# A change to a kernel

A Trainium2 kernel in raw Bass. Each change is traced through the code before it is run; then its result is given, and at the end why.

## The inputs

From the reference program:

~~~python
kernel_name = 'mk_gnn_ffn_d1_gnn_r8_880d69'
~~~

The reference program's inputs, by name, type and shape:

~~~text
x: float32 [1250, 512]
src: int32 [20000]
dst: int32 [20000]
L0_gnn_W1: float32 [512, 512]
L0_gnn_b1: float32 [512]
L0_gnn_W2: float32 [512, 512]
L0_gnn_b2: float32 [512]
L0_ffn_router_w: float32 [8, 512]
L0_ffn_router_b: float32 [8]
L0_ffn_fc1_w: float32 [8, 2048, 512]
L0_ffn_fc1_b: float32 [8, 2048]
L0_ffn_fc2_w: float32 [8, 512, 1024]
L0_ffn_fc2_b: float32 [8, 512]
~~~

## The kernel

This version passes the check below. Parts that the changes do not touch are left out, as marked.

~~~python
from contextlib import ExitStack
import concourse.bass as bass
from concourse import mybir
F32 = mybir.dt.float32
F32R = mybir.dt.float32r
BF16 = mybir.dt.bfloat16
FP8 = mybir.dt.float8e4
FP16 = mybir.dt.float16
I32 = mybir.dt.int32
ALU = mybir.AluOpType
ACT = mybir.ActivationFunctionType
AX = mybir.AxisListType
P = 128
N = 1250
D = 512
EDGES = 20000
NT = -(-N // P)
NP = NT * P
TAIL = N - (NT - 1) * P
EG = 4
GE = -(-EDGES // (EG * P))
ET = EG * GE
KD = D // P
EX = 8
TOP = 2
HID = 1024
CH = 6
PARTS_AT = (1, 3, 4, 6, 7, 8, 9)
ACT_CHUNKS = (1, 3, 2, 4, 5)
CW = KD * D
MAXT = (TOP * N + (P - 1) * EX + EX) // P
META = 4
ROW = D + META
EPS = 1e-5
NO_NODE = 4095
def build(nc, x, src, dst, W1, b1, W2, b2, rw, rb, wall, fc1b, fc2b, out):
    rows_dram = nc.dram_tensor("expert_rows", ((MAXT + 1) * P, ROW), F32).ap()
    with ExitStack() as ctx:
        def sb(name, shape, dt, c=ctx):
            return c.enter_context(nc.sbuf_tensor(name, shape, dt))
        def sem(name):
            return ctx.enter_context(nc.semaphore(name))
        ps = ctx.enter_context(nc.psum_tensor("ps", [P, 8, 512], F32))
        ident = sb("ident", [P, P], F32)
        xres = sb("xres", [P, NT, D], F32)
        gstart = sb("gstart", [1, EX + 1], I32)
        with nc.sbuf_tensor("raw", [P, CH, CW], F32) as raw:
            pass
        raw_in = [sem(f"raw_in{c}") for c in range(CH)]
        scattered = sem("scattered")
        out_stored = sem("out_stored")
        graph_block(nc, ctx, locals())
        expert_block(nc, ctx, locals())
def graph_block(nc, outer, env):
    x, src, dst, W1, b1, W2, b2, rw, rb, wall, fc2b, out = (env[k] for k in (
        "x", "src", "dst", "W1", "b1", "W2", "b2", "rw", "rb", "wall", "fc2b", "out"))
    ident, xres, raw, gstart, ps = (env[k] for k in ("ident", "xres", "raw", "gstart", "ps"))
    raw_in, scattered, out_stored, rows_dram = (env[k] for k in ("raw_in", "scattered", "out_stored", "rows_dram"))
    with ExitStack() as ctx:
        def sb(name, shape, dt):
            return ctx.enter_context(nc.sbuf_tensor(name, shape, dt))
        def sem(name):
            return ctx.enter_context(nc.semaphore(name))
        with (nc.sbuf_tensor("hot_d", [P, ET, P], BF16) as hot_d,
              nc.sbuf_tensor("flags", [P, NT * ET], BF16) as flags):
            pass
        with (nc.sbuf_tensor("hhi", [P, NT, D], F32R) as hhi,
              nc.sbuf_tensor("hlo", [P, NT, D], F32R) as hlo,
              nc.sbuf_tensor("dis_bc", [P, NP], F32) as dis_bc):
# ... lines 70 to 72 left out
        with nc.sbuf_tensor("CTx", [P, NT, NP], F32) as CTx:
            pass
        CT = sb("CT", [P, NT, NP], F32R)
        CTlo = sb("CTlo", [P, NT, NP], FP8)
        h = sb("h", [P, NT, D], F32)
        with (nc.sbuf_tensor("hot_s", [P, EG, NP], BF16) as hot_s,
              nc.sbuf_tensor("eyez", [P, 2 * NP], BF16) as eyez,
              nc.sbuf_tensor("iota", [P, NP], FP16) as iota,
              nc.sbuf_tensor("src_i", [P, ET], I32) as src_i,
              nc.sbuf_tensor("dst_i", [P, ET], I32) as dst_i):
            pass
        with nc.sbuf_tensor("ranges_row", [1, 2 * NP], F32) as spare:
            pass
        with nc.sbuf_tensor("h1T", [P, KD, NP], F32) as h1T:
            pass
        rows = sb("rows", [P, NT, ROW], F32)
        xn1 = rows[:, :, 0:D]
        blank = sb("blank", [P, ROW], F32)
        wts = sb("wts", [P, TOP, NT], F32)
        slots = sb("slots", [P, TOP, NT], I32)
        token = sb("token", [P, NT], F32)
        Wg = sb("Wg", [P, KD, D], F32)
        xn = sb("xn", [P, 2, D], F32)
        xnT = sb("xnT", [P, 2, KD, P], F32)
        b2_bc = sb("b2_bc", [P, D], F32)
# ... lines 98 to 113 left out
        t4 = sb("t4", [P, 4, NT], F32)
        ones_b = sb("ones_b", [P, P], BF16)
        ones_f = sb("ones_f", [P, P], F32)
        below = sb("below", [P, P], BF16)
        lg = sb("lg", [P, NT, EX], F32)
        valid = sb("valid", [P, NT], F32)
        iota_e = sb("iota_e", [P, NT, EX], F32)
        sc8 = sb("sc8", [P, 2, NT, EX], F32)
        top = sb("top", [P, TOP, NT, EX], F32)
        mx = sb("mx", [P, 6, NT], F32)
# ... lines 124 to 138 left out
        zero_out = sem("zero_out")
        pool_made = sem("pool_made")
# ... lines 141 to 146 left out
        xn_made = sem("xn_made")
# ... lines 148 to 174 left out
        lg_ps = sem("lg_ps")
        mem_made = sem("mem_made")
        rank_ps = sem("rank_ps")
        slots_made = sem("slots_made")
        cw_made = sem("cw_made")
        cwT_ps = sem("cwT_ps")
        cwT_made = sem("cwT_made")
        eb_ps = sem("eb_ps")
        GROUPS = [(0, 512), (512, 1024), (1024, NP)]
        bank = lambda i: ps[:, i, :]
# ... lines 185 to 187 left out
        def _(sp):
            sp.dma_start(dst_i[:, :], dst).then_inc(edges_in, 16)
            sp.dma_start(src_i[:, :], src).then_inc(edges_in, 16)
            xt = x[0:(NT - 1) * P, :].rearrange("(t p) d -> p t d", p=P)
            for i in range(3):
                sp.dma_start(xres[:, 3 * i:3 * i + 3, :], xt[:, 3 * i:3 * i + 3, :]).then_inc(x_in[i], 16)
            sp.dma_start(Wg[:, :, :], W1.rearrange("(k p) n -> p k n", p=P)).then_inc(w1_in, 16)
            sp.wait_ge(pool_made, 1)
            sp.dma_start(xres[0:TAIL, NT - 1, :], x[(NT - 1) * P:N, :]).then_inc(x_in[3], 16)
            sp.dma_start(b1c[:, :], b1).then_inc(consts_in, 16)
            sp.dma_start(rwT[:, :, :], rw.rearrange("(k p) e -> p k e", p=P)).then_inc(consts_in, 16)
            sp.dma_start(rb_bc[:, :], rb.partition_broadcast(P)).then_inc(consts_in, 16)
            sp.dma_start(b2_bc[:, :], b2.partition_broadcast(P)).then_inc(consts_in, 16)
            sp.wait_ge(pool_made, 18)
            for g in range(MAXT + 1):
                sp.dma_start(rows_dram[g * P:(g + 1) * P, :], blank[:, :]).then_inc(zero_out, 16)
            sp.dma_start(out[N:N + P, :], blank[:, 0:D]).then_inc(out_stored, 16)
            sp.wait_ge(h_ps, NT)
            sp.dma_start(Wg[:, :, :], W2.rearrange("(k p) n -> p k n", p=P)).then_inc(w2_in, 16)
            sp.wait_ge(hhi_made, NT)
            sp.wait_ge(hlo_made, NT)
            sp.dma_start(fc2b_sb, fc2b).then_inc(fc2b_in, 16)
            sp.wait_ge(agg2_ps, NT)
            for c in range(CH):
                sp.dma_start(raw[:, c, :], wall[c, :, :]).then_inc(raw_in[c], 16)
            for t in range(NT):
                n = P if t < NT - 1 else TAIL
                sp.wait_ge(agg2_out, NT + t + 1)
                sp.dma_start(out[t * P:t * P + n, :], xres[0:n, t, :]).then_inc(out_stored, 16)
        @block.gpsimd
        def _(pool):
            made = 0
            def step(ins):
                nonlocal made
                made += 1
                ins.then_inc(pool_made, 1)
                pool.wait_ge(pool_made, made)
            step(pool.memset(xres[:, NT - 1, :], 0.0))
            step(pool.memset(eyez[:, :], 0.0))
            mid = eyez[:, NP - P:NP]
            step(pool.affine_select(out=mid, in_=mid, compare_op=ALU.not_equal, fill=1.0, base=0,
                                    pattern=[[-1, P]], channel_multiplier=1))
            step(pool.memset(ident[:, :], 0.0))
            step(pool.affine_select(out=ident[:, :], in_=ident[:, :], compare_op=ALU.not_equal, fill=1.0,
                                    base=0, pattern=[[-1, P]], channel_multiplier=1))
            step(pool.memset(ones_b[:, :], 1.0))
            step(pool.iota(iota[:, :], pattern=[[1, NP]], base=1, channel_multiplier=0,
                           allow_small_or_imprecise_dtypes=True))
            step(pool.iota(spare[0:1, 0:GE], pattern=[[1, GE]], base=1, channel_multiplier=0,
                           allow_small_or_imprecise_dtypes=True))
            step(pool.iota(spare[0:1, GE:2 * GE], pattern=[[-1, GE]], base=GE, channel_multiplier=0,
                           allow_small_or_imprecise_dtypes=True))
            step(pool.memset(ones_f[:, :], 1.0))
            step(pool.affine_select(out=below[:, :], in_=ones_b[:, :], compare_op=ALU.is_gt, fill=0.0,
                                    base=0, pattern=[[1, P]], channel_multiplier=-1))
            step(pool.memset(valid[:, :], 1.0))
            step(pool.affine_select(out=valid[:, :], in_=valid[:, :], compare_op=ALU.is_gt, fill=0.0,
                                    base=N, pattern=[[-P, NT]], channel_multiplier=-1))
            step(pool.iota(iota_e[:, :, :], pattern=[[0, NT], [1, EX]], base=-EX, channel_multiplier=0,
                           allow_small_or_imprecise_dtypes=True))
            step(pool.iota(thr[:, :, :], pattern=[[0, EX], [P, NT]], base=0, channel_multiplier=0,
                           allow_small_or_imprecise_dtypes=True))
            step(pool.memset(blank[:, :], 0.0))
            step(pool.iota(blank[:, D:D + 1], pattern=[[0, 1]], base=N, channel_multiplier=1,
                           allow_small_or_imprecise_dtypes=True))
            step(pool.iota(token[:, :], pattern=[[P, NT]], base=0, channel_multiplier=1,
                           allow_small_or_imprecise_dtypes=True))
            for n in range(3 * NT):
                b, q = n // 3, n % 3
                m = min(4, NT - 4 * q)
                pool.wait_ge(ct_copied, n + 1)
                pool.wait_ge(ct_made, n + 1)
                pool.tensor_tensor(CTlo[:, 4 * q:4 * q + m, b * P:(b + 1) * P],
                                   xn[:, n % 2, 0:m * P].rearrange("p (k n) -> p k n", k=m),
                                   CT[:, 4 * q:4 * q + m, b * P:(b + 1) * P], ALU.subtract, saturate=False)\
                    .then_inc(ctlo_made, 1)
            pool.wait_ge(zero_out, 16 * (MAXT + 1))
            pool.wait_ge(slots_made, 1)
            for t in range(NT):
                n = P if t < NT - 1 else TAIL
                for k in range(TOP):
                    pool.indirect_dma_start(
                        rows_dram, bass.IndirectOffsetOnAxis(slots[0:n, k, t:t + 1], 0),
                        rows[0:n, t, :], None).then_inc(scattered, 16)
            pool.wait_ge(scattered, 16 * NT * TOP)
        @block.tensor
        def _(pe):
            pe.wait_ge(flags_made, 1)
# ... lines 276 to 280 left out
            def either(large, products):
                with pe.If(large != 0):
                    pe.wait_ge(whole_made, NT)
                    products(CTx, lambda part: part.bitcast(F32))
                with pe.Else():
                    products(CT, lambda part: part)
            def transposes(t, of, to):
                for k in range(KD):
                    tr = pe.transpose(to[:, k * P:(k + 1) * P], of[:, k * P:(k + 1) * P], ident[:, :])
                return tr
# ... lines 291 to 422 left out
            for t in range(NT):
                mm = pe.matmul(bank(5)[:, 0:EX], ones_b[:, :], mem_b[:, t, :], start=(t == 0),
                               stop=(t == NT - 1))
            mm.then_inc(rank_ps, 1)
            pe.wait_ge(fc2b_in, 16)
            pe.wait_ge(cw_made, 1)
            for t in range(NT + 2):
                if t < NT:
# ... lines 431 to 442 left out
            def root(n, to, of):
                act.wait_ge(var_made, n)
                act.activation(to, of, ACT.Sqrt).then_inc(root_made, 1)
# ... lines 446 to 513 left out
        def _(v):
            done = 0
            def link(ins):
                nonlocal done
                done += 1
                ins.then_inc(dve, 1)
                v.wait_ge(dve, done)
# ... lines 521 to 535 left out
            def stats(t):
                link(v.bn_stats(stat[:, :], xres[:, t, :]))
                link(v.bn_aggr(mv[:, t, :], stat[:, :]))
            def hot_d_part(i):
                a, b = ET * i // len(PARTS_AT), ET * (i + 1) // len(PARTS_AT)
                v.tensor_tensor(hot_d[:, a:b, :], iota[:, 0:P].unsqueeze(1).to_broadcast([P, b - a, P]),
                                dst_f[:, a:b].unsqueeze(2).to_broadcast([P, b - a, P]), ALU.is_equal)\
                 .then_inc(hot_d_made, 1)
# ... lines 544 to 547 left out
            def groups_used():
                v.wait_ge(flags_summed, 1)
                v.wait_ge(pool_made, 9)
                link(v.tensor_reduce(used, flat[0:1, 0:NT * ET].rearrange("p (b i j) -> p b i j", j=EG, b=NT),
                                     AX.X, ALU.max))
# ... lines 553 to 624 left out
            for t in range(NT):
                v.wait_ge(hhi_made, t + 1)
                v.scalar_tensor_tensor(hlo[:, t, :], h[:, t, :], dis[:, t:t + 1], hhi[:, t, :],
                                       ALU.mult, ALU.subtract).then_inc(hlo_made, 1)
            v.wait_ge(disbc_made, 1)
            n = 0
            for lo, hi in GROUPS:
                for j in range(KD):
                    v.wait_ge(agg1_ps, n + 1)
# ... lines 634 to 646 left out
            for m in range(NT):
# ... lines 648 to 657 left out
                v.tensor_scalar(xn1[:, m, :], xres[:, m, :], mv[:, m, 0:1], rs[:, m:m + 1],
                                ALU.subtract, ALU.mult).then_inc(xn_made, 1)
            v.wait_ge(lg_ps, NT)
            v.wait_ge(pool_made, 18)
            bc = lambda a: a.unsqueeze(2).to_broadcast([P, NT, EX])
            link(v.tensor_tensor(lg[:, :, :], bank(1)[:, 0:NT * EX].rearrange("p (t e) -> p t e", t=NT),
                                 rb_bc[:, :].unsqueeze(1).to_broadcast([P, NT, EX]), ALU.add))
            for k in range(TOP):
# ... lines 666 to 668 left out
                link(v.tensor_reduce(mx[:, 4, :], sc8[:, 1, :, :], AX.X, ALU.min))
                link(v.tensor_tensor(top[:, k, :, :], iota_e[:, :, :], bc(mx[:, 4, :]), ALU.is_equal))
                if k == 0:
                    v.tensor_scalar(rows[:, :, D + 1], mx[:, 4, :], 0.0, None, ALU.add)
                    link(v.scalar_tensor_tensor(lg[:, :, :], top[:, 0, :, :], -3.0e38, lg[:, :, :],
                                                ALU.mult, ALU.add))
            v.tensor_tensor(mx[:, 2, :], mx[:, 1, :], mx[:, 0, :], ALU.subtract).then_inc(var_made, 1)
            link(v.tensor_tensor(sc8[:, 0, :, :], top[:, 0, :, :], top[:, 1, :, :], ALU.add))
            v.tensor_tensor(mem_b[:, :, :], sc8[:, 0, :, :], bc(valid[:, :]), ALU.mult).then_inc(mem_made, 1)
            v.wait_ge(var_made, 6 + NT)
            v.wait_ge(root_made, 6 + NT)
            link(v.tensor_scalar(mx[:, 4, :], mx[:, 3, :], 1.0, None, ALU.add))
            link(v.reciprocal(wts[:, 0, :], mx[:, 4, :]))
            link(v.tensor_tensor(wts[:, 1, :], wts[:, 0, :], mx[:, 3, :], ALU.mult))
            v.tensor_scalar(rows[:, :, D], token[:, :], 0.0, None, ALU.add)
            v.tensor_scalar(rows[:, :, D + 2], wts[:, 0, :], 0.0, None, ALU.add)
            v.tensor_scalar(rows[:, :, D + 3], wts[:, 1, :], 0.0, None, ALU.add)
            v.wait_ge(rank_ps, 1)
            link(v.tensor_scalar(e8[:, 0, :], bank(5)[:, 0:EX], 1.0, None, ALU.max))
            link(v.tensor_tensor(cmp8[:, :, :], e8[:, 0, :].unsqueeze(2).to_broadcast([P, EX, NT]),
# ... lines 689 to 701 left out
            for k in range(TOP):
                link(v.tensor_tensor(sc8[:, 0, :, :], top[:, k, :, :], rank[:, :, :], ALU.mult))
                link(v.tensor_reduce(mx[:, 4, :], sc8[:, 0, :, :], AX.X, ALU.add))
                link(v.tensor_scalar(slots[:, k, :], mx[:, 4, :], 0.0, None, ALU.add))
            v.sem_inc(slots_made, 1)
            link(v.tensor_tensor(sc8[:, 0, :, :], top[:, 0, :, :], bc(wts[:, 0, :]), ALU.mult))
            link(v.tensor_tensor(sc8[:, 1, :, :], top[:, 1, :, :], bc(wts[:, 1, :]), ALU.mult))
            v.tensor_tensor(sc8[:, 0, :, :], sc8[:, 0, :, :], sc8[:, 1, :, :], ALU.add).then_inc(cw_made, 1)
            for t in range(NT):
                v.wait_ge(eb_ps, t + 1)
                v.tensor_tensor(xres[:, t, :], xres[:, t, :], bank((3, 4, 0)[t % 3]), ALU.add).then_inc(agg2_out, 1)
def expert_block(nc, outer, env):
    wall, fc1b, out = env["wall"], env["fc1b"], env["out"]
    ident, raw, gstart, ps = (env[k] for k in ("ident", "raw", "gstart", "ps"))
    raw_in, out_stored, rows_dram = env["raw_in"], env["out_stored"], env["rows_dram"]
    with ExitStack() as ctx:
        def sb(name, shape, dt):
            return ctx.enter_context(nc.sbuf_tensor(name, shape, dt))
        def sem(name):
            return ctx.enter_context(nc.semaphore(name))
        sb("raw_place2", [P, CH, CW], F32)
        whi = sb("whi", [P, CH, KD, D], F32R)
        wlo = sb("wlo", [P, CH, KD, D], F32R)
        bias = sb("bias", [P, 2, 2, D], F32)
        xg = sb("xg", [P, ROW], F32)
        meta = sb("meta", [P, META], F32)
        expert = sb("expert", [P, 1], F32)
        gated = sb("gated", [P, TOP], F32)
        row_w = sb("row_w", [P, 1], F32)
        row_i = sb("row_i", [P, 1], I32)
        xhi = sb("xhi", [P, KD, P], F32R)
# ... lines 733 to 745 left out
        x_loaded = sem("x_loaded")
        xT_ps = sem("xT_ps")
# ... lines 748 to 758 left out
        y_out = sem("y_out")
        y_added = sem("y_added")
        rows_set = sem("rows_set")
        expert_set = sem("expert_set")
        meta_used = sem("meta_used")
        meta_kept = sem("meta_kept")
        tick = sem("tick")
        XT, Y = 6, 7
        bank = lambda i: ps[:, i, :]
        chunk = lambda w, c: w[:, c, :, :].rearrange("p k n -> p (k n)")
        x_tiles = rows_dram.rearrange("(g p) d -> g p d", p=P)
        def hi_ready(eng, e, c):
            if c == 0:
                eng.wait_ge(hi_dve, e + 1)
            else:
                eng.wait_ge(hi_act, (CH - 1) * e + ACT_CHUNKS.index(c) + 1)
        def lo_ready(eng, e, c):
            if c < 3:
                eng.wait_ge(lo_dve, 3 * e + c + 1)
            else:
                eng.wait_ge(lo_pool, 3 * e + c - 2)
        def tiles(eng, e):
            first = eng.value_load(gstart[0:1, bass.ds(e, 1)], min_val=0, max_val=MAXT - 1)
            last = eng.value_load(gstart[0:1, bass.ds(e + 1, 1)], min_val=1, max_val=MAXT)
            return first, last
        block = ctx.enter_context(nc.Block())
        @block.sync
        def _(sp):
            def load_bias(e):
                sp.dma_start(bias[:, :, :, :].rearrange("p q g n -> p (q g n)"),
                             fc1b[bass.ds(e, 1), :].rearrange("a n -> (a n)").partition_broadcast(P))\
                  .then_inc(bias_in, 16)
            load_bias(0)
            with sp.Fori(0, EX - 1) as e:
                for c in range(CH):
                    hi_ready(sp, e, c)
                    sp.sem_inc(tick, 1)
                    lo_ready(sp, e, c)
                    sp.sem_inc(tick, 1)
                    sp.dma_start(raw[:, c, :], wall[bass.ds(e * CH + CH + c, 1), :, :]
                                 .rearrange("a p n -> (a p) n")).then_inc(raw_in[c], 16)
                sp.wait_ge(bias_free, e + 1)
                load_bias(e + 1)
        @block.gpsimd
        def _(pool):
            def add_y():
                pool.indirect_dma_start(out, bass.IndirectOffsetOnAxis(row_i[:, :], 0), ysb[:, :], None,
                                        compute_op=ALU.add).then_inc(y_added, 16)
            pool.iota(row_i[:, :], pattern=[[0, 1]], base=N, channel_multiplier=1)
            pool.memset(row_w[:, :], 0.0).then_inc(rows_set, 1)
            pool.wait_ge(rows_set, 1)
            pool.dma_start(ysb[0:1, :], rows_dram[0:1, 0:D]).then_inc(y_added, 16)
            pool.wait_ge(out_stored, 16 * (NT + 1))
            with pool.Fori(0, EX) as e:
                for c in (3, 4, 5):
                    hi_ready(pool, e, c)
                    pool.tensor_tensor(chunk(wlo, c), raw[:, c, :], chunk(whi, c), ALU.subtract)\
                        .then_inc(lo_pool, 1)
                first, last = tiles(pool, e)
                with pool.Fori(first, last) as g:
                    pool.wait_ge(y_out, g + 1)
                    pool.wait_ge(y_added, 16 * g + 16)
                    pool.sem_inc(tick, 1)
                    pool.wait_ge(meta_kept, g + 1)
                    pool.sem_inc(tick, 1)
                    add_y()
            total = pool.value_load(gstart[0:1, EX:EX + 1], min_val=1, max_val=MAXT)
            pool.wait_ge(y_out, total + 1)
            pool.wait_ge(y_added, 16 * total + 16)
            pool.sem_inc(tick, 1)
            pool.wait_ge(meta_kept, total + 1)
            pool.sem_inc(tick, 1)
            add_y()
            pool.wait_ge(y_added, 16 * total + 32)
            pool.sem_inc(tick, 1)
        @block.tensor
        def _(pe):
            def transposes(to, of):
                for k in range(KD):
                    tr = pe.transpose(to[:, k * P:(k + 1) * P], of[:, k * P:(k + 1) * P], ident[:, :])
                return tr
            pe.wait_ge(x_loaded, 16)
            transposes(bank(Y), xg).then_inc(y_ps, 1)
            transposes(bank(XT), xg).then_inc(xT_ps, 1)
            pe.sem_inc(fc1_ps, 1)
            def product(o, hi, lo, c, e=None, part=(0, 3 * KD), start=True, stop=True):
                steps = [(k, l, w) for l, w in ((hi, whi), (lo, whi), (hi, wlo)) for k in range(KD)]
                for n in range(*part):
                    if n == 0:
                        hi_ready(pe, e, c)
                    if n == 2 * KD:
                        lo_ready(pe, e, c)
                    k, l, w = steps[n]
                    mm = pe.matmul(o, l[:, k, :], w[:, c, k, :], start=start and n == 0,
                                   stop=stop and n == len(steps) - 1)
                return mm
            with pe.Fori(0, EX) as e:
                first, last = tiles(pe, e)
                with pe.Fori(first, last) as g:
                    def turn(q):
                        pe.wait_ge(a_made, 2 * g + q + 1)
                        transposes(bank(4 + q), a[:, q, :]).then_inc(aT_ps, 1)
                    pe.wait_ge(xhi_made, g + 1)
                    product(bank(0), xhi, xlo, 0, e, (0, KD), stop=False)
                    pe.wait_ge(xlo_made, g + 1)
                    product(bank(0), xhi, xlo, 0, e, (KD, 3 * KD)).then_inc(fc1_ps, 1)
                    for c in (1, 2):
                        product(bank(c), xhi, xlo, c, e).then_inc(fc1_ps, 1)
                    product(bank(3), xhi, xlo, 3, e, (0, KD), stop=False)
                    turn(0)
                    product(bank(3), xhi, xlo, 3, e, (KD, 3 * KD)).then_inc(fc1_ps, 1)
                    pe.wait_ge(ahi_made, 2 * g + 1)
                    pe.wait_ge(alo_made, 2 * g + 1)
                    pe.wait_ge(y_out, g + 1)
                    product(bank(Y), ahi[:, 0, :, :], alo[:, 0, :, :], 4, e, (0, 7), stop=False)
                    turn(1)
                    product(bank(Y), ahi[:, 0, :, :], alo[:, 0, :, :], 4, e, (7, 3 * KD), stop=False)
                    pe.wait_ge(x_loaded, 16 * g + 32)
                    transposes(bank(XT), xg).then_inc(xT_ps, 1)
                    pe.wait_ge(ahi_made, 2 * g + 2)
                    product(bank(Y), ahi[:, 1, :, :], alo[:, 1, :, :], 5, e, (0, KD), start=False, stop=False)
                    pe.wait_ge(alo_made, 2 * g + 2)
                    product(bank(Y), ahi[:, 1, :, :], alo[:, 1, :, :], 5, e, (KD, 3 * KD), start=False)\
                        .then_inc(y_ps, 1)
        @block.scalar
        def _(act):
            def load_x(g):
                act.wait_ge(meta_kept, g)
                act.dma_start(xg[:, :], x_tiles[bass.ds(g, 1), :, :].rearrange("a p d -> (a p) d"))\
                   .then_inc(x_loaded, 16)
            def weigh_y(g):
                act.wait_ge(y_added, 16 * g + 16)
                act.wait_ge(meta_kept, g + 1)
                act.wait_ge(y_ps, g + 1)
                act.activation(ysb[:, :], bank(Y), ACT.Copy, scale=row_w[:, :]).then_inc(y_out, 1)
            def copy_x(n):
                act.wait_ge(xT_ps, n)
                act.activation(xhi[:, :, :].rearrange("p k n -> p (k n)"), bank(XT), ACT.Copy)\
                   .then_inc(xhi_made, 1)
            act.dma_start(xg[:, :], x_tiles[0, :, :]).then_inc(x_loaded, 16)
            copy_x(1)
            act.wait_ge(rows_set, 1)
            act.preload_act_table(ACT.Silu)
            with act.Fori(0, EX) as e:
                for c in ACT_CHUNKS:
                    if c == 4:
                        first, last = tiles(act, e)
                        act.wait_ge(y_ps, first + 1)
                    act.wait_ge(raw_in[c], 16 * e + 16)
                    act.activation(chunk(whi, c), raw[:, c, :], ACT.Copy).then_inc(hi_act, 1)
                with act.Fori(first, last) as g:
                    act.wait_ge(xT_ps, g + 1)
                    load_x(g + 1)
                    weigh_y(g)
                    for q in range(2):
                        act.wait_ge(t1_made, 2 * g + q + 1)
                        act.activation(sl[:, q, :], t1[:, q, :], ACT.Silu).then_inc(sl_made, 1)
                        act.wait_ge(aT_ps, 2 * g + q + 1)
                        act.activation(ahi[:, q, :, :].rearrange("p k n -> p (k n)"), bank(4 + q), ACT.Copy)\
                           .then_inc(ahi_made, 1)
                    copy_x(g + 2)
            total = act.value_load(gstart[0:1, EX:EX + 1], min_val=1, max_val=MAXT)
            weigh_y(total)
        @block.vector
        def _(v):
            def lower_x(n):
                v.wait_ge(xhi_made, n)
                v.tensor_tensor(xlo[:, :, :].rearrange("p k n -> p (k n)"), bank(XT),
                                xhi[:, :, :].rearrange("p k n -> p (k n)"), ALU.subtract).then_inc(xlo_made, 1)
            def keep_meta():
                v.tensor_copy(meta[:, :], xg[:, D:ROW]).then_inc(meta_kept, 1)
            v.memset(expert[:, :], float(-EX)).then_inc(expert_set, 1)
            v.wait_ge(expert_set, 1)
            v.wait_ge(x_loaded, 16)
            keep_meta()
            lower_x(1)
            with v.Fori(0, EX) as e:
                v.wait_ge(raw_in[0], 16 * e + 16)
                v.tensor_copy(chunk(whi, 0), raw[:, 0, :]).then_inc(hi_dve, 1)
                for c in range(3):
                    if c == 2:
                        v.wait_ge(bias_in, 16 * e + 16)
                    hi_ready(v, e, c)
                    v.tensor_tensor(chunk(wlo, c), raw[:, c, :], chunk(whi, c), ALU.subtract).then_inc(lo_dve, 1)
                first, last = tiles(v, e)
                with v.Fori(first, last) as g:
                    def gate(q):
                        v.wait_ge(fc1_ps, 4 * g + 2 * q + 2)
                        v.tensor_tensor(t1[:, q, :], bank(2 * q), bias[:, q, 0, :], ALU.add).then_inc(t1_made, 1)
                    def up(q):
                        v.wait_ge(fc1_ps, 4 * g + 2 * q + 3)
                        v.tensor_tensor(a[:, q, :], bank(2 * q + 1), bias[:, q, 1, :], ALU.add)\
                         .then_inc(u_made, 1)
                        v.wait_ge(u_made, 2 * g + q + 1)
                        v.wait_ge(sl_made, 2 * g + q + 1)
                        v.tensor_tensor(a[:, q, :], a[:, q, :], sl[:, q, :], ALU.mult).then_inc(a_made, 1)
                    def lower_a(q):
                        v.wait_ge(ahi_made, 2 * g + q + 1)
                        v.tensor_tensor(alo[:, q, :, :].rearrange("p k n -> p (k n)"), bank(4 + q),
                                        ahi[:, q, :, :].rearrange("p k n -> p (k n)"), ALU.subtract)\
                         .then_inc(alo_made, 1)
                    gate(0)
                    up(0)
                    gate(1)
                    lower_a(0)
                    up(1)
                    lower_a(1)
                    lower_x(g + 2)
                    v.wait_ge(y_added, 16 * g + 32)
                    v.tensor_scalar(row_i[:, :], meta[:, 0:1], 0.0, None, ALU.add).then_inc(meta_used, 1)
                    v.scalar_tensor_tensor(gated[:, 0:1], meta[:, 1:2], expert[:, :], meta[:, 2:3],
                                           ALU.is_equal, ALU.mult).then_inc(meta_used, 1)
                    v.scalar_tensor_tensor(gated[:, 1:2], meta[:, 1:2], expert[:, :], meta[:, 3:4],
                                           ALU.not_equal, ALU.mult).then_inc(meta_used, 1)
                    v.wait_ge(meta_used, 3 * g + 3)
                    v.tensor_tensor(row_w[:, :], gated[:, 0:1], gated[:, 1:2], ALU.add)
                    keep_meta()
                v.sem_inc(bias_free, 1)
                v.tensor_scalar(expert[:, :], expert[:, :], 1.0, None, ALU.add).then_inc(expert_set, 1)
                v.wait_ge(expert_set, e + 2)
def kernel(**inputs):
    import numpy as np
    import concourse.bacc as bacc
    from concourse.bass_utils import run_bass_kernel_spmd
    arr = {k: np.asarray(v) for k, v in inputs.items()}
    def edges(a, pad):
        whole = np.full(ET * P, pad, np.int32)
        whole[:EDGES] = a
        return np.ascontiguousarray(whole.reshape(ET, P).T)
    fc1 = arr["L0_ffn_fc1_w"].reshape(EX, 2, 2, D, KD, P).transpose(0, 2, 1, 5, 4, 3).reshape(EX, 4, P, CW)
    fc2 = arr["L0_ffn_fc2_w"].reshape(EX, D, 2, KD, P).transpose(0, 2, 4, 3, 1).reshape(EX, 2, P, CW)
    arrays = {
        "x": arr["x"],
        "src": edges(arr["src"], 0),
        "dst": edges(arr["dst"], NO_NODE),
        "W1": arr["L0_gnn_W1"],
        "b1": np.ascontiguousarray(arr["L0_gnn_b1"].reshape(KD, P).T),
        "W2": arr["L0_gnn_W2"],
        "b2": arr["L0_gnn_b2"],
        "rw": np.ascontiguousarray(arr["L0_ffn_router_w"].T),
        "rb": arr["L0_ffn_router_b"],
        "wall": np.ascontiguousarray(np.concatenate([fc1, fc2], axis=1).reshape(EX * CH, P, CW)),
        "fc1b": np.ascontiguousarray(
            arr["L0_ffn_fc1_b"].reshape(EX, 2, 2, D).transpose(0, 2, 1, 3).reshape(EX, 4 * D)),
        "fc2b": arr["L0_ffn_fc2_b"],
    }
    nc = bacc.Bacc("TRN2", target_bir_lowering=False, num_devices=1)
    args = [nc.dram_tensor(f"in_{k}", a.shape, mybir.dt.from_np(a.dtype), kind="ExternalInput").ap()
            for k, a in arrays.items()]
    out = nc.dram_tensor("out", (N + P, D), F32, kind="ExternalOutput").ap()
    build(nc, *args, out)
    r = run_bass_kernel_spmd(nc, [{f"in_{k}": a for k, a in arrays.items()}], core_ids=[0])
    return r.results[0]["out"][:N]
~~~

## The check

Each version is built for the chip and then run in the instruction-level simulator with its race detector on. The run must end, and the outputs must be finite and agree with the reference within bounds. A version can fail by a data race, a semaphore race, a deadlock, NaN or inf, wrong values, a read of memory that it has not written, or a refusal by the build. The simulator fills memory that was never written with NaN and refuses most reads of bytes that still belong to an earlier tile.

## Change 1, to the kernel above

~~~diff
--- before.py
+++ after.py
@@ -29,12 +29,11 @@
 ACT_CHUNKS = (1, 3, 2, 4, 5)
 CW = KD * D
 MAXT = (TOP * N + (P - 1) * EX + EX) // P
-META = 4
-ROW = D + META
+GT = MAXT + 2
 EPS = 1e-5
 NO_NODE = 4095
 def build(nc, x, src, dst, W1, b1, W2, b2, rw, rb, wall, fc1b, fc2b, out):
-    rows_dram = nc.dram_tensor("expert_rows", ((MAXT + 1) * P, ROW), F32).ap()
+    rows_dram = nc.dram_tensor("expert_inputs", (N + P, D), F32).ap()
     with ExitStack() as ctx:
         def sb(name, shape, dt, c=ctx):
             return c.enter_context(nc.sbuf_tensor(name, shape, dt))
@@ -43,19 +42,23 @@
         ps = ctx.enter_context(nc.psum_tensor("ps", [P, 8, 512], F32))
         ident = sb("ident", [P, P], F32)
         xres = sb("xres", [P, NT, D], F32)
+        tok_i = sb("tok_i", [P, GT], I32)
+        tok_w = sb("tok_w", [P, GT], F32)
         gstart = sb("gstart", [1, EX + 1], I32)
         with nc.sbuf_tensor("raw", [P, CH, CW], F32) as raw:
             pass
         raw_in = [sem(f"raw_in{c}") for c in range(CH)]
-        scattered = sem("scattered")
+        rows_stored = sem("rows_stored")
         out_stored = sem("out_stored")
         graph_block(nc, ctx, locals())
         expert_block(nc, ctx, locals())
 def graph_block(nc, outer, env):
     x, src, dst, W1, b1, W2, b2, rw, rb, wall, fc2b, out = (env[k] for k in (
         "x", "src", "dst", "W1", "b1", "W2", "b2", "rw", "rb", "wall", "fc2b", "out"))
-    ident, xres, raw, gstart, ps = (env[k] for k in ("ident", "xres", "raw", "gstart", "ps"))
-    raw_in, scattered, out_stored, rows_dram = (env[k] for k in ("raw_in", "scattered", "out_stored", "rows_dram"))
+    ident, xres, raw, tok_i, tok_w, gstart, ps = (env[k] for k in (
+        "ident", "xres", "raw", "tok_i", "tok_w", "gstart", "ps"))
+    raw_in, rows_stored, out_stored, rows_dram = (env[k] for k in (
+        "raw_in", "rows_stored", "out_stored", "rows_dram"))
     with ExitStack() as ctx:
         def sb(name, shape, dt):
             return ctx.enter_context(nc.sbuf_tensor(name, shape, dt))
@@ -83,14 +86,20 @@
             pass
         with nc.sbuf_tensor("ranges_row", [1, 2 * NP], F32) as spare:
             pass
-        with nc.sbuf_tensor("h1T", [P, KD, NP], F32) as h1T:
-            pass
-        rows = sb("rows", [P, NT, ROW], F32)
-        xn1 = rows[:, :, 0:D]
-        blank = sb("blank", [P, ROW], F32)
+        h1T = sb("h1T", [P, KD, NP], F32)
+        xn1 = h1T[:, :, :].rearrange("p a b -> p (a b)").rearrange("p (t d) -> p t d", t=NT)
         wts = sb("wts", [P, TOP, NT], F32)
-        slots = sb("slots", [P, TOP, NT], I32)
+        slot = sb("slot", [P, TOP, NT], I32)
+        part_i = sb("part_i", [P, 2, TOP, NT], I32)
+        part_f = sb("part_f", [P, 2, TOP, NT], F32)
         token = sb("token", [P, NT], F32)
+        iota_g = sb("iota_g", [P, NT, GT], F32)
+        pad_row = sb("pad_row", [P, 1], F32)
+        ct_flat = CTx[:, :, :].rearrange("p k n -> p (k n)")
+        at_place = ct_flat[:, 0:TOP * NT * P].rearrange("p (k t n) -> p k t n", k=TOP, t=NT)
+        in_tile = ct_flat[:, TOP * NT * P:TOP * NT * (P + 3 * GT)].rearrange(
+            "p (k t q g) -> p k t q g", k=TOP, t=NT, q=3)
+        id_w = sb("id_w", [P, 2, GT], F32)
         Wg = sb("Wg", [P, KD, D], F32)
         xn = sb("xn", [P, 2, D], F32)
         xnT = sb("xnT", [P, 2, KD, P], F32)
@@ -114,6 +123,7 @@
         t4 = sb("t4", [P, 4, NT], F32)
         ones_b = sb("ones_b", [P, P], BF16)
         ones_f = sb("ones_f", [P, P], F32)
+        iota_p = sb("iota_p", [P, P], F32)
         below = sb("below", [P, P], BF16)
         lg = sb("lg", [P, NT, EX], F32)
         valid = sb("valid", [P, NT], F32)
@@ -175,7 +185,8 @@
         lg_ps = sem("lg_ps")
         mem_made = sem("mem_made")
         rank_ps = sem("rank_ps")
-        slots_made = sem("slots_made")
+        spots_made = sem("spots_made")
+        table_ps = sem("table_ps")
         cw_made = sem("cw_made")
         cwT_ps = sem("cwT_ps")
         cwT_made = sem("cwT_made")
@@ -198,15 +209,19 @@
             sp.dma_start(rwT[:, :, :], rw.rearrange("(k p) e -> p k e", p=P)).then_inc(consts_in, 16)
             sp.dma_start(rb_bc[:, :], rb.partition_broadcast(P)).then_inc(consts_in, 16)
             sp.dma_start(b2_bc[:, :], b2.partition_broadcast(P)).then_inc(consts_in, 16)
-            sp.wait_ge(pool_made, 18)
-            for g in range(MAXT + 1):
-                sp.dma_start(rows_dram[g * P:(g + 1) * P, :], blank[:, :]).then_inc(zero_out, 16)
-            sp.dma_start(out[N:N + P, :], blank[:, 0:D]).then_inc(out_stored, 16)
+            sp.wait_ge(pool_made, 3)
+            zeros = eyez[:, 0:2 * D].bitcast(F32)
+            sp.dma_start(rows_dram[N:N + P, :], zeros).then_inc(zero_out, 16)
+            sp.dma_start(out[N:N + P, :], zeros).then_inc(zero_out, 16)
             sp.wait_ge(h_ps, NT)
             sp.dma_start(Wg[:, :, :], W2.rearrange("(k p) n -> p k n", p=P)).then_inc(w2_in, 16)
             sp.wait_ge(hhi_made, NT)
             sp.wait_ge(hlo_made, NT)
             sp.dma_start(fc2b_sb, fc2b).then_inc(fc2b_in, 16)
+            for t in range(NT):
+                n = P if t < NT - 1 else TAIL
+                sp.wait_ge(xn_made, NT + t + 1)
+                sp.dma_start(rows_dram[t * P:t * P + n, :], xn1[0:n, t, :]).then_inc(rows_stored, 16)
             sp.wait_ge(agg2_ps, NT)
             for c in range(CH):
                 sp.dma_start(raw[:, c, :], wall[c, :, :]).then_inc(raw_in[c], 16)
@@ -247,10 +262,13 @@
                            allow_small_or_imprecise_dtypes=True))
             step(pool.iota(thr[:, :, :], pattern=[[0, EX], [P, NT]], base=0, channel_multiplier=0,
                            allow_small_or_imprecise_dtypes=True))
-            step(pool.memset(blank[:, :], 0.0))
-            step(pool.iota(blank[:, D:D + 1], pattern=[[0, 1]], base=N, channel_multiplier=1,
+            step(pool.iota(token[:, :], pattern=[[P, NT]], base=1, channel_multiplier=1,
                            allow_small_or_imprecise_dtypes=True))
-            step(pool.iota(token[:, :], pattern=[[P, NT]], base=0, channel_multiplier=1,
+            step(pool.iota(iota_g[:, :, :], pattern=[[0, NT], [1, GT]], base=0, channel_multiplier=0,
+                           allow_small_or_imprecise_dtypes=True))
+            step(pool.iota(iota_p[:, :], pattern=[[1, P]], base=1, channel_multiplier=0,
+                           allow_small_or_imprecise_dtypes=True))
+            step(pool.iota(pad_row[:, :], pattern=[[0, 1]], base=N + 1, channel_multiplier=1,
                            allow_small_or_imprecise_dtypes=True))
             for n in range(3 * NT):
                 b, q = n // 3, n % 3
@@ -261,15 +279,6 @@
                                    xn[:, n % 2, 0:m * P].rearrange("p (k n) -> p k n", k=m),
                                    CT[:, 4 * q:4 * q + m, b * P:(b + 1) * P], ALU.subtract, saturate=False)\
                     .then_inc(ctlo_made, 1)
-            pool.wait_ge(zero_out, 16 * (MAXT + 1))
-            pool.wait_ge(slots_made, 1)
-            for t in range(NT):
-                n = P if t < NT - 1 else TAIL
-                for k in range(TOP):
-                    pool.indirect_dma_start(
-                        rows_dram, bass.IndirectOffsetOnAxis(slots[0:n, k, t:t + 1], 0),
-                        rows[0:n, t, :], None).then_inc(scattered, 16)
-            pool.wait_ge(scattered, 16 * NT * TOP)
         @block.tensor
         def _(pe):
             pe.wait_ge(flags_made, 1)
@@ -424,6 +433,13 @@
                 mm = pe.matmul(bank(5)[:, 0:EX], ones_b[:, :], mem_b[:, t, :], start=(t == 0),
                                stop=(t == NT - 1))
             mm.then_inc(rank_ps, 1)
+            pe.wait_ge(spots_made, 1)
+            for i in range(TOP * NT):
+                k, t = i % TOP, i // TOP
+                mm = pe.matmul(bank(1)[:, 0:2 * GT], at_place[:, k, t, :],
+                               in_tile[:, k, t, 1:3, :].rearrange("p q g -> p (q g)"),
+                               start=(i == 0), stop=(i == TOP * NT - 1))
+            mm.then_inc(table_ps, 1)
             pe.wait_ge(fc2b_in, 16)
             pe.wait_ge(cw_made, 1)
             for t in range(NT + 2):
@@ -627,6 +643,7 @@
                 v.scalar_tensor_tensor(hlo[:, t, :], h[:, t, :], dis[:, t:t + 1], hhi[:, t, :],
                                        ALU.mult, ALU.subtract).then_inc(hlo_made, 1)
             v.wait_ge(disbc_made, 1)
+            v.wait_ge(zero_out, 32)
             n = 0
             for lo, hi in GROUPS:
                 for j in range(KD):
@@ -658,7 +675,7 @@
                 v.tensor_scalar(xn1[:, m, :], xres[:, m, :], mv[:, m, 0:1], rs[:, m:m + 1],
                                 ALU.subtract, ALU.mult).then_inc(xn_made, 1)
             v.wait_ge(lg_ps, NT)
-            v.wait_ge(pool_made, 18)
+            v.wait_ge(pool_made, 19)
             bc = lambda a: a.unsqueeze(2).to_broadcast([P, NT, EX])
             link(v.tensor_tensor(lg[:, :, :], bank(1)[:, 0:NT * EX].rearrange("p (t e) -> p t e", t=NT),
                                  rb_bc[:, :].unsqueeze(1).to_broadcast([P, NT, EX]), ALU.add))
@@ -669,7 +686,6 @@
                 link(v.tensor_reduce(mx[:, 4, :], sc8[:, 1, :, :], AX.X, ALU.min))
                 link(v.tensor_tensor(top[:, k, :, :], iota_e[:, :, :], bc(mx[:, 4, :]), ALU.is_equal))
                 if k == 0:
-                    v.tensor_scalar(rows[:, :, D + 1], mx[:, 4, :], 0.0, None, ALU.add)
                     link(v.scalar_tensor_tensor(lg[:, :, :], top[:, 0, :, :], -3.0e38, lg[:, :, :],
                                                 ALU.mult, ALU.add))
             v.tensor_tensor(mx[:, 2, :], mx[:, 1, :], mx[:, 0, :], ALU.subtract).then_inc(var_made, 1)
@@ -680,9 +696,9 @@
             link(v.tensor_scalar(mx[:, 4, :], mx[:, 3, :], 1.0, None, ALU.add))
             link(v.reciprocal(wts[:, 0, :], mx[:, 4, :]))
             link(v.tensor_tensor(wts[:, 1, :], wts[:, 0, :], mx[:, 3, :], ALU.mult))
-            v.tensor_scalar(rows[:, :, D], token[:, :], 0.0, None, ALU.add)
-            v.tensor_scalar(rows[:, :, D + 2], wts[:, 0, :], 0.0, None, ALU.add)
-            v.tensor_scalar(rows[:, :, D + 3], wts[:, 1, :], 0.0, None, ALU.add)
+            for q in (wts[:, 0, :], wts[:, 1, :], token[:, :]):
+                f = v.tensor_tensor(q, q, valid[:, :], ALU.mult)
+            link(f)
             v.wait_ge(rank_ps, 1)
             link(v.tensor_scalar(e8[:, 0, :], bank(5)[:, 0:EX], 1.0, None, ALU.max))
             link(v.tensor_tensor(cmp8[:, :, :], e8[:, 0, :].unsqueeze(2).to_broadcast([P, EX, NT]),
@@ -702,18 +718,37 @@
             for k in range(TOP):
                 link(v.tensor_tensor(sc8[:, 0, :, :], top[:, k, :, :], rank[:, :, :], ALU.mult))
                 link(v.tensor_reduce(mx[:, 4, :], sc8[:, 0, :, :], AX.X, ALU.add))
-                link(v.tensor_scalar(slots[:, k, :], mx[:, 4, :], 0.0, None, ALU.add))
-            v.sem_inc(slots_made, 1)
+                link(v.tensor_scalar(slot[:, k, :], mx[:, 4, :], 0.0, None, ALU.add))
+            v.tensor_scalar(part_i[:, 0, :, :], slot[:, :, :], P.bit_length() - 1, None, ALU.arith_shift_right)
+            link(v.tensor_scalar(part_i[:, 1, :, :], slot[:, :, :], P - 1, None, ALU.bitwise_and))
+            v.tensor_scalar(part_f[:, 0, :, :], part_i[:, 0, :, :], 0.0, None, ALU.add)
+            link(v.tensor_scalar(part_f[:, 1, :, :], part_i[:, 1, :, :], 1.0, None, ALU.add))
+            for k in range(TOP):
+                over = lambda a, n: a.unsqueeze(2).to_broadcast([P, NT, n])
+                v.tensor_tensor(at_place[:, k, :, :], iota_p[:, :].unsqueeze(1).to_broadcast([P, NT, P]),
+                                over(part_f[:, 1, k, :], P), ALU.is_equal)
+                link(v.tensor_tensor(in_tile[:, k, :, 0, :], iota_g[:, :, :], over(part_f[:, 0, k, :], GT),
+                                     ALU.is_equal))
+                v.tensor_tensor(in_tile[:, k, :, 1, :], in_tile[:, k, :, 0, :], over(token[:, :], GT), ALU.mult)
+                link(v.tensor_tensor(in_tile[:, k, :, 2, :], in_tile[:, k, :, 0, :], over(wts[:, k, :], GT),
+                                     ALU.mult))
+            v.sem_inc(spots_made, 1)
             link(v.tensor_tensor(sc8[:, 0, :, :], top[:, 0, :, :], bc(wts[:, 0, :]), ALU.mult))
             link(v.tensor_tensor(sc8[:, 1, :, :], top[:, 1, :, :], bc(wts[:, 1, :]), ALU.mult))
             v.tensor_tensor(sc8[:, 0, :, :], sc8[:, 0, :, :], sc8[:, 1, :, :], ALU.add).then_inc(cw_made, 1)
+            v.wait_ge(table_ps, 1)
+            v.tensor_copy(tok_w[:, :], bank(1)[:, GT:2 * GT])
+            link(v.tensor_copy(id_w[:, 0, :], bank(1)[:, 0:GT]))
+            link(v.tensor_scalar(id_w[:, 1, :], id_w[:, 0, :], 0.0, pad_row[:, :], ALU.is_equal, ALU.mult))
+            v.scalar_tensor_tensor(tok_i[:, :], id_w[:, 0, :], -1.0, id_w[:, 1, :], ALU.add, ALU.add)
             for t in range(NT):
                 v.wait_ge(eb_ps, t + 1)
                 v.tensor_tensor(xres[:, t, :], xres[:, t, :], bank((3, 4, 0)[t % 3]), ALU.add).then_inc(agg2_out, 1)
 def expert_block(nc, outer, env):
     wall, fc1b, out = env["wall"], env["fc1b"], env["out"]
-    ident, raw, gstart, ps = (env[k] for k in ("ident", "raw", "gstart", "ps"))
-    raw_in, out_stored, rows_dram = env["raw_in"], env["out_stored"], env["rows_dram"]
+    ident, raw, tok_i, tok_w, gstart, ps = (env[k] for k in ("ident", "raw", "tok_i", "tok_w", "gstart", "ps"))
+    raw_in, rows_stored, out_stored, rows_dram = (env[k] for k in (
+        "raw_in", "rows_stored", "out_stored", "rows_dram"))
     with ExitStack() as ctx:
         def sb(name, shape, dt):
             return ctx.enter_context(nc.sbuf_tensor(name, shape, dt))
@@ -723,10 +758,8 @@
         whi = sb("whi", [P, CH, KD, D], F32R)
         wlo = sb("wlo", [P, CH, KD, D], F32R)
         bias = sb("bias", [P, 2, 2, D], F32)
-        xg = sb("xg", [P, ROW], F32)
-        meta = sb("meta", [P, META], F32)
-        expert = sb("expert", [P, 1], F32)
-        gated = sb("gated", [P, TOP], F32)
+        xg = sb("xg", [P, D], F32)
+        next_i = sb("next_i", [P, 1], I32)
         row_w = sb("row_w", [P, 1], F32)
         row_i = sb("row_i", [P, 1], I32)
         xhi = sb("xhi", [P, KD, P], F32R)
@@ -759,14 +792,11 @@
         y_out = sem("y_out")
         y_added = sem("y_added")
         rows_set = sem("rows_set")
-        expert_set = sem("expert_set")
-        meta_used = sem("meta_used")
-        meta_kept = sem("meta_kept")
+        next_set = sem("next_set")
         tick = sem("tick")
         XT, Y = 6, 7
         bank = lambda i: ps[:, i, :]
         chunk = lambda w, c: w[:, c, :, :].rearrange("p k n -> p (k n)")
-        x_tiles = rows_dram.rearrange("(g p) d -> g p d", p=P)
         def hi_ready(eng, e, c):
             if c == 0:
                 eng.wait_ge(hi_dve, e + 1)
@@ -804,11 +834,20 @@
             def add_y():
                 pool.indirect_dma_start(out, bass.IndirectOffsetOnAxis(row_i[:, :], 0), ysb[:, :], None,
                                         compute_op=ALU.add).then_inc(y_added, 16)
+            def load_x(n):
+                pool.wait_ge(next_set, n)
+                pool.sem_inc(tick, 1)
+                pool.indirect_dma_start(xg[:, :], None, rows_dram,
+                                        bass.IndirectOffsetOnAxis(next_i[:, :], 0)).then_inc(x_loaded, 16)
+            pool.wait_ge(rows_stored, 16 * NT)
+            load_x(1)
             pool.iota(row_i[:, :], pattern=[[0, 1]], base=N, channel_multiplier=1)
             pool.memset(row_w[:, :], 0.0).then_inc(rows_set, 1)
             pool.wait_ge(rows_set, 1)
             pool.dma_start(ysb[0:1, :], rows_dram[0:1, 0:D]).then_inc(y_added, 16)
-            pool.wait_ge(out_stored, 16 * (NT + 1))
+            pool.wait_ge(out_stored, 16 * NT)
+            pool.wait_ge(xT_ps, 1)
+            load_x(2)
             with pool.Fori(0, EX) as e:
                 for c in (3, 4, 5):
                     hi_ready(pool, e, c)
@@ -819,14 +858,13 @@
                     pool.wait_ge(y_out, g + 1)
                     pool.wait_ge(y_added, 16 * g + 16)
                     pool.sem_inc(tick, 1)
-                    pool.wait_ge(meta_kept, g + 1)
+                    add_y()
+                    pool.wait_ge(xT_ps, g + 2)
                     pool.sem_inc(tick, 1)
-                    add_y()
+                    load_x(g + 3)
             total = pool.value_load(gstart[0:1, EX:EX + 1], min_val=1, max_val=MAXT)
             pool.wait_ge(y_out, total + 1)
             pool.wait_ge(y_added, 16 * total + 16)
-            pool.sem_inc(tick, 1)
-            pool.wait_ge(meta_kept, total + 1)
             pool.sem_inc(tick, 1)
             add_y()
             pool.wait_ge(y_added, 16 * total + 32)
@@ -882,22 +920,16 @@
                         .then_inc(y_ps, 1)
         @block.scalar
         def _(act):
-            def load_x(g):
-                act.wait_ge(meta_kept, g)
-                act.dma_start(xg[:, :], x_tiles[bass.ds(g, 1), :, :].rearrange("a p d -> (a p) d"))\
-                   .then_inc(x_loaded, 16)
             def weigh_y(g):
                 act.wait_ge(y_added, 16 * g + 16)
-                act.wait_ge(meta_kept, g + 1)
+                act.wait_ge(rows_set, g + 1)
                 act.wait_ge(y_ps, g + 1)
                 act.activation(ysb[:, :], bank(Y), ACT.Copy, scale=row_w[:, :]).then_inc(y_out, 1)
             def copy_x(n):
                 act.wait_ge(xT_ps, n)
                 act.activation(xhi[:, :, :].rearrange("p k n -> p (k n)"), bank(XT), ACT.Copy)\
                    .then_inc(xhi_made, 1)
-            act.dma_start(xg[:, :], x_tiles[0, :, :]).then_inc(x_loaded, 16)
             copy_x(1)
-            act.wait_ge(rows_set, 1)
             act.preload_act_table(ACT.Silu)
             with act.Fori(0, EX) as e:
                 for c in ACT_CHUNKS:
@@ -907,8 +939,6 @@
                     act.wait_ge(raw_in[c], 16 * e + 16)
                     act.activation(chunk(whi, c), raw[:, c, :], ACT.Copy).then_inc(hi_act, 1)
                 with act.Fori(first, last) as g:
-                    act.wait_ge(xT_ps, g + 1)
-                    load_x(g + 1)
                     weigh_y(g)
                     for q in range(2):
                         act.wait_ge(t1_made, 2 * g + q + 1)
@@ -925,12 +955,12 @@
                 v.wait_ge(xhi_made, n)
                 v.tensor_tensor(xlo[:, :, :].rearrange("p k n -> p (k n)"), bank(XT),
                                 xhi[:, :, :].rearrange("p k n -> p (k n)"), ALU.subtract).then_inc(xlo_made, 1)
-            def keep_meta():
-                v.tensor_copy(meta[:, :], xg[:, D:ROW]).then_inc(meta_kept, 1)
-            v.memset(expert[:, :], float(-EX)).then_inc(expert_set, 1)
-            v.wait_ge(expert_set, 1)
+            def set_next(n):
+                v.tensor_scalar(next_i[:, :], tok_i[:, bass.ds(n - 1, 1)], 0.0, None, ALU.add)\
+                 .then_inc(next_set, 1)
+            set_next(1)
             v.wait_ge(x_loaded, 16)
-            keep_meta()
+            set_next(2)
             lower_x(1)
             with v.Fori(0, EX) as e:
                 v.wait_ge(raw_in[0], 16 * e + 16)
@@ -963,19 +993,14 @@
                     lower_a(0)
                     up(1)
                     lower_a(1)
+                    v.wait_ge(y_added, 16 * g + 32)
+                    v.tensor_scalar(row_i[:, :], tok_i[:, bass.ds(g, 1)], 0.0, None, ALU.add)
+                    v.tensor_scalar(row_w[:, :], tok_w[:, bass.ds(g, 1)], 0.0, None, ALU.add)\
+                     .then_inc(rows_set, 1)
                     lower_x(g + 2)
-                    v.wait_ge(y_added, 16 * g + 32)
-                    v.tensor_scalar(row_i[:, :], meta[:, 0:1], 0.0, None, ALU.add).then_inc(meta_used, 1)
-                    v.scalar_tensor_tensor(gated[:, 0:1], meta[:, 1:2], expert[:, :], meta[:, 2:3],
-                                           ALU.is_equal, ALU.mult).then_inc(meta_used, 1)
-                    v.scalar_tensor_tensor(gated[:, 1:2], meta[:, 1:2], expert[:, :], meta[:, 3:4],
-                                           ALU.not_equal, ALU.mult).then_inc(meta_used, 1)
-                    v.wait_ge(meta_used, 3 * g + 3)
-                    v.tensor_tensor(row_w[:, :], gated[:, 0:1], gated[:, 1:2], ALU.add)
-                    keep_meta()
+                    v.wait_ge(x_loaded, 16 * g + 32)
+                    set_next(g + 3)
                 v.sem_inc(bias_free, 1)
-                v.tensor_scalar(expert[:, :], expert[:, :], 1.0, None, ALU.add).then_inc(expert_set, 1)
-                v.wait_ge(expert_set, e + 2)
 def kernel(**inputs):
     import numpy as np
     import concourse.bacc as bacc
~~~

### Trace

1. The diff, in order.
- Constants: META and ROW go; GT = MAXT + 2. `rows_dram` becomes (N+P, D). `tok_i` and `tok_w` [P, GT] are new outer tensors; `scattered` becomes `rows_stored`.
- Graph tensors: `rows` and `blank` go. `h1T` is kept, with `xn1` as a view of it. `at_place` and `in_tile` are views of `CTx`. New: `slot`, `part_i`, `part_f`, `iota_g`, `iota_p`, `pad_row`, `id_w`.
- SP: zeros come from `eyez`, and the `xn1` tiles are stored.
- Pool: 19 steps, scatter removed. PE: a table matmul into bank 1. DVE: `zero_out` wait, masking, one-hots, table read.
- Expert: Pool gathers `xg` through `next_i`; `meta`, `expert` and `gated` go. `rows_set` now counts per tile, and `lower_x` moves later.

2. Sizes. MAXT = (2500 + 1016 + 8)//128 = 27, so GT = 29. `h1T` holds 4·1280 = 5120 floats and `xn1` 10·512 = 5120. `at_place` takes 2560 floats and `in_tile` 20·87 = 1740, so 4300 of the 12800 in `CTx`. Added bytes per partition are near 2460 against about 2224 removed, so growth is small.

3. Pool counts. xres 1, eyez 2–3, ident 4–5, ones_b 6, iota 7, spare 8–9, ones_f 10, below 11, valid 12–13, iota_e 14, thr 15, token 16, iota_g 17, iota_p 18, pad_row 19. `v.wait_ge(pool_made, 19)` covers all of them. SP's wait for 3 covers both `eyez` writes.

4. Is `eyez[:, 0:2 * D]` zero, and does it stay so until the DMAs have read it? The diagonal lies in columns 1152–1279 and the view takes 0–1023, which as F32 is 512 columns. `eyez` starts 10240 B into the region that `h1T` (20480 B) reuses. DVE's `v.wait_ge(zero_out, 32)` precedes the loop over `agg1_ps`; 32 is the whole total of two DMAs. The lines writing h1T are left out, but their chain begins in that loop.

5. Is the pad zeroing of `out` and `rows_dram` ordered before the expert's use? `out_stored` drops to 16·NT. The chain is zero_out 32, then DVE, then xn_made, then SP's row stores, then Pool's `rows_stored` wait at 160. That orders both zero writes. Row stores cover rows 0–1249 and zeros cover 1250–1377, so they are disjoint.

6. Does SP's wait for `xn_made` NT+t+1 stall? The second layer norm adds one per m; the first's increments are left out. Nothing that norm needs is issued by SP after this wait: W2 and fc2b go first, raw loads later.

7. CT reuse. DVE writes `at_place` after `rank_ps`. The Trainium skill says matmuls start and complete in program order, so the aggregate matmuls reading CT are done by then. Pool's reads of the reused part of CT precede through `ctlo_made`, on which the aggregation rests; those lines are left out.

8. The table by hand. Slot 300: 300>>7 = 2, 300&127 = 44. `part_f` is 2 and 45; `iota_g` starts at 0, `iota_p` at 1, so tile 2, place 44. The 20 matmuls sum token+1 into columns 0–28 of bank 1 and weights into 29–57. An occupied slot gives token+1−1. An empty one gives 0−1+(N+1+p) = N+p, a distinct pad row. Invalid nodes are multiplied by `valid`, so they add 0. Both operands are F32, and one-hot sums of such ids are exact.

9. Waits in that code. Each link on `in_tile` waits for completion, and VectorE is strict FIFO, so `at_place` is done before `spots_made`. PE waits for it. DVE's earlier read of lg in bank 1 is before `spots_made`, so start=True destroys nothing live. DVE then waits `table_ps`. PE's next lines, with cwT's bank, are left out; the printed eb banks are 3, 4, 0. No cycle forms: PE emits `table_ps` before needing anything after DVE's wait.

10. Could the row stores still be reading `xn1` when the expert reuses it? No engine waits for `rows_stored` inside the graph block. With raw's place held at 49152 B (lines left out), xn1 lies near 133632–154112 and bias at 147456–155648, so `load_bias(0)` may overwrite tiles 6–9. Chunks 4–5 of wlo overlap too, but Pool writes them after `rows_stored`. SP issues the bias load only after six raw loads, the `agg2_out` waits and the block's end, so on the clock the small stores are long done. A formal edge would depend on what the block's end covers, which is not printed. On the same layout the replaced code's `blank` read (154272–156320), counted only by `out_stored`, lay under bias and xg likewise. This remains an open risk.

11. Expert prologue. DVE `set_next(1)`; Pool gathers load 1, x_loaded 16. PE transposes, xT_ps 1. DVE `set_next(2)` follows x_loaded 16, so gather 1 has finished with `next_i`. Pool's load 2 waits xT_ps 1 and next_set 2, so xg is free.

12. Trip g=0. ACT `weigh_y(0)` needs y_added 16, rows_set 1, y_ps 1: all from the prologue. Pool add_y(0) gives y_added 32. PE needs x_loaded 32 (load 2), then xT_ps 2. DVE waits y_added 32, writes row_i and row_w, rows_set 2; after `lower_x(2)` and x_loaded 32, `set_next(3)`. Pool's load 3 waits xT_ps 2 and next_set 3. Trip g=10: x_loaded 192 is load 12, issued in trip 9. Last possible g=26: `set_next(29)` reads column 28 of 29, in bounds.

13. Is a cycle formed by moving `lower_x` behind y_added? add_y(g) depends on y_ps g+1, made in trip g−1, and rows_set g+1, also trip g−1. Pool's wait for xT_ps g+2 follows add_y(g), so it cannot hold back the y_added 16g+32 that DVE waits for in trip g.

14. Overwrites. row_i is free after y_added 16g+32, and row_w because `weigh_y(g)` precedes add_y. Pool reads row_i after y_out, which follows rows_set, which follows row_i in DVE order. The rows_set increments by Pool and DVE are ordered through y_added. `bias_free` still follows the `u_made` wait covering bias reads.

15. Operands. Shift and mask act on int32 in SBUF; the gather is a Pool DMA; no Pool compute touches PSUM. Dynamic one-column slices by g are of the kind `tiles` already takes.

16. The riskiest new access is the row store's read of xn1 against the first bias load, followed by bank 1 beside the unseen cwT lines. The printed waits close the gather's counts, its index buffer, the table and the pad rows. The forecast is a pass, with the bias overlap as the main doubt.

Verdict before the run: it passes the check (chance of passing: 66 in 100).

### Result

The version failed with a data race.

~~~text
RaceCondition: Single-core race (core 0)
WRITE(next_i) without proper synchronization with prior op READ(h1T) that updates rows_stored to 160, but this WRITE only waited on rows_stored >= 0. The prior op is SDMA packets on HWDGE queue of SP (qSPDynamicHW) engines 0,1,2,3,4,5,6,7,8,9,10,11,12,13 (#24 on engine 0).
Prior Instruction I-91 :  SP DMACopy wait:S[xn_made]>=20 out=[dt.float32@expert_inputs_set+589824:[[512, 98], [1, 512]]] in=[dt.float32@h1T_set+4608:[[5120, 98], [1, 512]]] queue=qSPDynamicHW mode=Copy oob_is_err=True cce_op=AluOpType.bypass single_packet=False ant_dge_precooked=True  update:S[rows_stored]+=16
Current Instruction I-5201 : DVE TensorScalarPtr out=[dt.int32@next_i_set:[[1, 128], [1, 1]]] in=[dt.int32@tok_i_set:[[29, 128], [1, 1]], 0] op0=AluOpType.add reverse0=False op1=AluOpType.bypass reverse1=False apply_transpose=False is_tensor_scalar_addr=False is_scalar_tensor_tensor=False is_tensor_tensor_scan=False negate_second_output=False  update:S[next_set]++1
Prior Instruction Traceback:
  File
~~~

## Trying a fix

Step 10 found it: the `rows_stored` 160 store still reads `xn1` (`h1T`), and DVE's `next_i` write is another overwriter beside `bias`, waiting on no `rows_stored`. Moving Pool's wait to the graph block's end, where the `scattered` wait stood, should cover every expert write at once.

~~~diff
--- before.py
+++ after.py
@@ -280,4 +280,5 @@
                                    CT[:, 4 * q:4 * q + m, b * P:(b + 1) * P], ALU.subtract, saturate=False)\
                     .then_inc(ctlo_made, 1)
+            pool.wait_ge(rows_stored, 16 * NT)
         @block.tensor
         def _(pe):
@@ -840,5 +841,4 @@
                 pool.indirect_dma_start(xg[:, :], None, rows_dram,
                                         bass.IndirectOffsetOnAxis(next_i[:, :], 0)).then_inc(x_loaded, 16)
-            pool.wait_ge(rows_stored, 16 * NT)
             load_x(1)
             pool.iota(row_i[:, :], pattern=[[0, 1]], base=N, channel_multiplier=1)
~~~

All ten row stores, 160 in all, finish before Pool leaves the graph block. The passing kernel let ACT read `rows_dram` right after that block on Pool's `scattered` wait alone, so the block's end very likely orders all engines. No cycle forms: Pool owes the graph nothing after `ctlo_made`. No space is added. The doubt is a later fault hidden behind this race, such as in the gather loop. Chance of passing: 83 in 100.

The patched version passed the check.

The pass confirms that Pool's wait, now before the graph block's end, orders the ten row stores before the expert's writes on every engine; the patched version was not run on a chip. It cures the fault, and the gather still follows the wait in Pool's queue. What it gives up is any overlap of the last stores with the expert's first work. The code of the block's end is not printed; that it holds the other engines back is borne out by the pass alone.

## Why change 1 failed

A wait orders only what follows it, and no semaphore put DVE's `set_next(1)` behind Pool's wait in the expert block. Before the change, `pool.wait_ge(scattered, 16 * NT * TOP)` held the graph block open until the reads of `rows` were done.

The Trainium skill says that only the full semaphore count shows a DMA's data has landed, so a chip has no guarantee either. Damage there is unclear: the stores are issued before SP's `agg2_out` waits, which is no proof that their reads are done (not run).

The trace in hindsight. Step 10 asked the right question and noted that "No engine waits for `rows_stored` inside the graph block", then weighed it by "on the clock the small stores are long done", though it kept the risk open. Elapsed time is not an order.

Its layout figures were also wrong. With `xg` following `bias`, they put `next_i` at 157696, past the end of `xn1` at 154112, while the message places it inside tile 9. So step 10 named only `bias` and chunks 4–5 of `wlo`, and step 11 accepted `set_next(1)` without asking whose bytes `next_i` took over. Step 16 then wrongly counted the gather's index buffer among the things that the printed waits close.

The printed code showed the gap: the change removed a completion wait from the end of the graph block and put none there for the new stores. The comparison with `blank` in step 10 settled nothing.

The `bias` overlap that step 10 feared is likely real at other addresses. In the patched version `load_bias(0)` comes after the block whose end now waits for `rows_stored`, so it is ordered too.

To carry over. When a change replaces DMAs whose completion was awaited inside a block, check that the new DMAs' semaphore is awaited before that block ends, or that every later write over the bytes they read is otherwise ordered after their completion. A wait on one engine in the next block does not protect reused SBUF from another engine's first write unless a semaphore puts that write after the wait.
